# A change to a kernel

A Trainium2 kernel in raw Bass. Each change is traced through the code before it is run; then its result is given, and at the end why.

## The inputs

From the reference program:

~~~python
kernel_name = 'mk_perceiver_d1_seqx_r4_4c530e'
~~~

The reference program's inputs, by name, type and shape:

~~~text
x: float32 [32, 32, 256]
ctx_1024: float32 [32, 257, 256]
L0_xattn_Wq: float32 [256, 1024]
L0_xattn_Wkv: float32 [256, 2048]
L0_xattn_Wout: float32 [1024, 256]
L0_xattn_bout: float32 [256]
L0_attn_Wqkv: float32 [768, 256]
L0_attn_bqkv: float32 [768]
L0_attn_gq: float32 [256]
L0_attn_gk: float32 [256]
L0_attn_Wout: float32 [256, 256]
L0_attn_bout: float32 [256]
L0_attn_gout: float32 [256]
L0_ffn_packed_weight: int32 [16384]
L0_ffn_weight_scale: float32 [1]
L0_ffn_bias: float32 [256]
~~~

## The kernel

This version passes the check below. Parts that the changes do not touch are left out, as marked.

~~~python
from contextlib import ExitStack
import numpy as np
import concourse.bass as bass
from concourse import mybir
P = 128
D = 256
KD = D // P
BATCH, NQ, NKV = 32, 32, 257
TILES = BATCH * NQ // P
TB = P // NQ
H, DH = 16, 64
INNER = H * DH
HP = H // 2
GQ = 8
G = NQ // GQ
M = NKV // NQ + 1
MR = M * GQ
# ... lines 18 to 20 left out
KVW = P + HH
SCALE = float(DH) ** -0.5
LN_EPS, RMS_EPS, LIN_EPS = 1e-5, 1.1920929e-07, 1e-6
# ... lines 24 to 39 stand in the diff
C_SIN = C_COS + D
C_EYE = C_SIN + D
C_ABSENT = C_EYE + GQ
C_B = C_ABSENT + G * M
# ... lines 44 to 48 left out
def constants():
# ... lines 50 to 60 left out
    c[:, C_EYE:C_EYE + GQ] = p[:, None] % GQ == np.arange(GQ)[None, :]
    absent = np.zeros((P, G, M), np.float32)
    absent[:, :, M - 1] = NEG
    absent[p % GQ == 0, 0, M - 1] = 0.0
    c[:, C_ABSENT:C_ABSENT + G * M] = absent.reshape(P, G * M)
# ... lines 66 to 68 left out
def build(nc, a, out):
    with ExitStack() as ctx:
        def sb(name, shape, dt=F32):
            return ctx.enter_context(nc.sbuf_tensor(name, shape, dt))
        def ps(name):
            return ctx.enter_context(nc.psum_tensor(name, [P, 512], F32))
# ... lines 75 to 79 left out
        eye8 = const[:, C_EYE:C_EYE + GQ]
        absent = const[:, C_ABSENT:C_ABSENT + G * M]
        of_batch = const[:, C_B:C_B + TB]
# ... lines 83 to 89 stand in the diff
        sw = sb("sw", [P, KD, 3 * D])
        sbias = sb("sbias", [P, 3 * D])
        gains = sb("gains", [P, 2 * D])
# ... lines 93 to 109 left out
        ln_stats = sb("ln_stats", [P, 6])
        ln_mv = sb("ln_mv", [P, 2])
        ln_var = sb("ln_var", [P, 1])
# ... lines 113 to 119 stand in the diff
        sc_max = sb("sc_max", [P, TB * G])
        sc_off = sb("sc_off", [P, TB * G, M])
        expd = sb("expd", [P, TB * G, M])
        sc_sum = sb("sc_sum", [P, TB * G])
        sc_inv = sb("sc_inv", [P, TB * G])
        prob = sb("prob", [P, TB * G, M])
        spread = sb("spread", [P, TB * G, M - 1, GQ])
        prob9 = sb("prob9", [TB, TB, H])
        prob_t = sb("prob_t", [P, 2 * TB, P])
# ... lines 129 to 135 stand in the diff
        b_mv = sb("b_mv", [P, 2])
        b_var = sb("b_var", [P, 1])
        b_rstd = sb("b_rstd", [P, 1])
# ... lines 139 to 176 left out
        f_q = sb("f_q", [P, D])
        f_r = sb("f_r", [P, D])
        f_i = sb("f_i", [P, D], BF16)
# ... lines 180 to 193 stand in the diff
            y_filled y_set y_sq_set y_mean_set y_rinv_set y_g_set x2_set x2_b_set
            f_stats_set f_mv_set f_var_set f_rstd_set f_xn_set amax_set amax_g_set act_inv_set act_scale_set
            dq_set dq_w_set f_q_set f_r_set f_i_set f_t_filled f_t_set f_filled x3_set out_stored""".split()
# ... lines 197 to 199 left out
        def _(sp):
            def load_keys_t(t):
                sp.dma_start(keys_t[:, :, :, 0:NKV].rearrange("p k b j -> p (k b) j"),
                             a["ctx_t"][t]).then_inc(s["keys_t_in"], 16)
            def load_keys(t):
                sp.dma_start(keys[:, :, :, :], a["ctx_k"][t]).then_inc(s["keys_in"], 16)
                sp.dma_start(key9[:, :], a["ctx_9"][t]).then_inc(s["keys_in"], 16)
            def broadcast(o, name, w, done):
                sp.dma_start(o, a[name].rearrange("(o n) -> o n", o=1).to_broadcast([P, w])).then_inc(s[done], 16)
            x_v = a["x"].rearrange("(t p) d -> p t d", p=P)
            wq_v = a["wq"].rearrange("(k p) n -> p k n", p=P)
            sp.dma_start(x_all[:, 0, :], x_v[:, 0, :]).then_inc(s["x0_in"], 16)
            sp.dma_start(const[:, 0:P], a["const"][:, 0:P]).then_inc(s["ident_in"], 16)
# ... lines 213 to 222 stand in the diff
            load_keys(0)
            broadcast(bo[:, :], "bo", D, "bo_in")
            sp.dma_start(wv[:, :, :], a["wv"].rearrange("(k p) n -> p k n", p=P)).then_inc(s["wv_in"], 16)
            sp.dma_start(wo[:, :, :], a["wo"].rearrange("(c p) n -> p c n", p=P)).then_inc(s["wo_in"], 16)
# ... lines 227 to 229 left out
            sp.dma_start(sw[:, :, :], a["swqkv_t"].rearrange("(k p) n -> p k n", p=P)).then_inc(s["self_in"], 16)
            sp.dma_start(swo[:, :, :], a["swo_t"].rearrange("(k p) n -> p k n", p=P)).then_inc(s["self_in"], 16)
# ... lines 232 to 235 left out
            sp.dma_start(packed[:, :, :], a["packed_t"].rearrange("(k p) n -> p k n", p=P)).then_inc(s["ffn_in"], 16)
            def stores(t):
# ... lines 238 to 246 stand in the diff
            step(0, False)
            with sp.Fori(1, TILES - 1) as t:
# ... lines 249 to 251 left out
            sp.wait_ge(s["out_stored"], 16 * TILES)
        @block.tensor
        def _(pe):
            mm = nc.tensor.matmul
            def ring_job(n, phase, c):
                if isinstance(n, int) and n + c < RING:
# ... lines 258 to 264 stand in the diff
                last.then_inc(s["xn_t_filled"], 1)
            def q_jobs(t, n, phase):
                pe.wait_ge(s["xn_t_set"], t + 1)
                for j in range(J_Q):
                    if isinstance(t, int) and t == 0:
                        pe.wait_ge(s[f"wq{j}_in"], 16)
                    bank = ring_job(n, phase, j)
                    for c in range(4):
                        hp = 4 * j + c
                        for k in range(KD):
# ... lines 275 to 320 stand in the diff
                for k in range(KD):
# ... lines 322 to 345 stand in the diff
                            for half in range(2):
                                h = 2 * (4 * j + c) + half
                                last = mm(bank[half * DH:(half + 1) * DH, c * P:(c + 1) * P],
                                          wv[:, k, h * DH:(h + 1) * DH],
# ... lines 350 to 362 stand in the diff
                    last = nc.tensor.transpose(ps_z[:, k * P:(k + 1) * P], b_xn[:, k * P:(k + 1) * P], ident)
                last.then_inc(s["b_xn_t_filled"], 1)
            def back_qkv(u):
                pe.wait_ge(s["b_xn_t_set"], u + 1)
                for bank, at, width, filled in ((ps_x, 0, 2 * D, "qk_filled"), (ps_y, 2 * D, D, "v_filled")):
                    for k in range(KD):
                        last = mm(bank[:, 0:width], b_xn_t[:, k, :], sw[:, k, at:at + width],
                                  start=(k == 0), stop=(k == KD - 1))
                    last.then_inc(s[filled], 1)
            def back_kv(u, more=True):
                pe.wait_ge(s["mix9_set"], u + 2 if more else u + 1)
                pe.wait_ge(s["feat_set"], 2 * u + 2)
                pe.wait_ge(s["v_of_set"], u + 1)
                for k in range(KD):
                    nc.tensor.transpose(ps_z[:, k * P:(k + 1) * P], feat[:, k * P:(k + 1) * P], ident)
                    kf = feat[:, D + k * P:D + (k + 1) * P]
                    mm((ps_x, ps_y)[k][:, :], kf, v_of[:, :, k * P:(k + 1) * P], start=True, stop=True)
                    last = mm(ps_z[:, D + k * TB:D + (k + 1) * TB], kf, of_batch, start=True, stop=True)
                last.then_inc(s["kv_filled"], 1)
            def back_num(u):
                pe.wait_ge(s["qf_t_set"], u + 1)
                pe.wait_ge(s["state_set"], 4 * u + 4)
                for k in range(KD):
                    for b in range(TB):
                        last = mm(ps_x[b * NQ:(b + 1) * NQ, k * KVW:(k + 1) * KVW], qf_t[:, k, b * NQ:(b + 1) * NQ],
                                  state[:, k, b, :], start=True, stop=True)
                last.then_inc(s["num_filled"], 1)
            def back_lin(u):
                pe.wait_ge(s["lin_set"], u + 1)
                for k in range(KD):
                    last = nc.tensor.transpose(ps_z[:, k * P:(k + 1) * P], lin[:, k * P:(k + 1) * P], ident)
                last.then_inc(s["lin_t_filled"], 1)
            def back_out(u):
                pe.wait_ge(s["lin_t_set"], u + 1)
                for k in range(KD):
                    last = mm(ps_y[:, 0:D], lin_t[:, k, :], swo[:, k, :], start=(k == 0), stop=(k == KD - 1))
                last.then_inc(s["y_filled"], 1)
            def back_quant(u):
                pe.wait_ge(s["f_i_set"], u + 1)
                for k in range(KD):
                    last = nc.tensor.transpose(ps_z[:, k * 64:(k + 1) * 64].bitcast(BF16),
                                               f_i[:, k * P:(k + 1) * P], ident16[:, :])
                last.then_inc(s["f_t_filled"], 1)
            def back_ffn(u):
                pe.wait_ge(s["f_t_set"], u + 1)
                for k in range(KD):
                    last = mm(ps_x[:, 0:D], f_t[:, k, :], fw[:, k, :], start=(k == 0), stop=(k == KD - 1))
# ... lines 410 to 470 stand in the diff
            pe.wait_ge(s["self_in"], 16 * 7)
            pe.wait_ge(s["ident16_set"], 1)
            pe.wait_ge(s["fw_set"], 1)
# ... lines 474 to 478 left out
            back_qkv(u)
            back_kv(u, more=False)
# ... lines 481 to 486 left out
        def _(act):
            def copy(o, i):
                return nc.scalar.activation(o, i, ACT.Copy)
            def drain(n, c, o, i):
                act.wait_ge(s["ring_filled"], n + (c + 1))
                copy(o, i).then_inc(s["ring_drained"], 1)
# ... lines 493 to 506 stand in the diff
            def drain_mix(n, phase, jobs):
                for j in jobs:
# ... lines 509 to 516 stand in the diff
                copy(mix9[:, :, :, :], ps_z[:, 0:KD * TB * H]).then_inc(s["mix9_set"], 1)
            def back_xn(u):
                act.wait_ge(s["b_xn_t_filled"], u + 1)
                copy(b_xn_t[:, :, :], ps_z[:, 0:D]).then_inc(s["b_xn_t_set"], 1)
            def back_squares(u):
                act.wait_ge(s["qk_set"], u + 1)
                for i in range(2):
                    if i:
                        act.wait_ge(s["sq_set"], 2 * u + 1)
                    elif not (isinstance(u, int) and u == 0):
                        act.wait_ge(s["sq_set"], 2 * u)
                    nc.scalar.activation(junk[:, :], qk[:, i * D:(i + 1) * D], ACT.Square,
                                         accum_out=sq[:, i:i + 1]).then_inc(s["sq_set"], 1)
            def back_qf(u):
                act.wait_ge(s["kv_filled"], u + 1)
                copy(qf_t[:, :, :], ps_z[:, 0:D]).then_inc(s["qf_t_set"], 1)
            def back_lin(u):
                act.wait_ge(s["lin_t_filled"], u + 1)
                copy(lin_t[:, :, :], ps_z[:, 0:D]).then_inc(s["lin_t_set"], 1)
            def back_y(u):
                act.wait_ge(s["y_set"], u + 1)
                nc.scalar.activation(junk_y[:, :], y[:, :], ACT.Square, accum_out=y_sq[:, :]).then_inc(s["y_sq_set"], 1)
            def back_quant(u):
                act.wait_ge(s["f_t_filled"], u + 1)
# ... lines 541 to 586 stand in the diff
            step(TILES - 1, False, True)
            u = TILES - 1
            for stage in (back_xn, back_squares, back_qf, back_lin, back_y, back_quant):
                stage(u)
        @block.vector
        def _(dve):
# ... lines 593 to 598 left out
            def normalise(t1, src, mv, rstd, rstd_s, o, o_s):
                dve.wait_ge(s[rstd_s], t1)
                V.tensor_scalar(o, src, mv[:, 0:1], rstd[:, 0:1], ALU.subtract, ALU.mult).then_inc(s[o_s], 1)
            def front_moments(t):
                stats_s, count = ("ln_stats_first", t + 1) if isinstance(t, int) else ("ln_stats_set", t - 1)
                moments(x_all[:, t, :], ln_stats, stats_s, count, ln_mv, "ln_mv_set")
            def front_norm(t):
# ... lines 606 to 619 stand in the diff
                dve.wait_ge(s["sc_set"], TB * t + TB)
                V.tensor_tensor(sc[:, :, :].rearrange("p (b g) m -> p b (g m)", b=TB),
                                sc[:, :, :].rearrange("p (b g) m -> p b (g m)", b=TB),
                                absent.unsqueeze(1).to_broadcast([P, TB, G * M]), ALU.add).then_inc(s["sc_added"], 1)
                dve.wait_ge(s["sc_added"], t + 1)
                V.tensor_reduce(sc_max[:, :], sc[:, :, :], X, ALU.max).then_inc(s["max_set"], 1)
                dve.wait_ge(s["max_set"], t + 1)
                V.tensor_tensor(sc_off[:, :, :], sc[:, :, :],
                                sc_max[:, :].unsqueeze(2).to_broadcast([P, TB * G, M]), ALU.subtract)\
                    .then_inc(s["off_set"], 1)
            def softmax_prob(t):
                dve.wait_ge(s["exp_set"], t + 1)
                V.tensor_reduce(sc_sum[:, :], expd[:, :, :], X, ALU.add).then_inc(s["sum_set"], 1)
                dve.wait_ge(s["sum_set"], t + 1)
                V.reciprocal(sc_inv[:, :], sc_sum[:, :]).then_inc(s["inv_set"], 1)
                dve.wait_ge(s["inv_set"], t + 1)
                V.tensor_tensor(prob[:, :, :], expd[:, :, :],
                                sc_inv[:, :].unsqueeze(2).to_broadcast([P, TB * G, M]), ALU.mult)\
                    .then_inc(s["prob_set"], 1)
                dve.wait_ge(s["prob_set"], t + 1)
                for j in range(2):
                    at = slice(8 * j, 8 * j + 8)
                    V.tensor_tensor(spread[:, at, :, :],
# ... lines 643 to 660 stand in the diff
            def back_norm(u):
                normalise(u + 1, x1[:, :], b_mv, b_rstd, "b_rstd_set", b_xn[:, :], "b_xn_set")
            def back_bias(u):
                dve.wait_ge(s["qk_filled"], u + 1)
                V.tensor_tensor(qk[:, :], ps_x[:, :], sbias[:, 0:2 * D], ALU.add).then_inc(s["qk_set"], 1)
# ... lines 666 to 668 left out
                V.tensor_tensor(v[:, :], ps_y[:, 0:D], sbias[:, 2 * D:3 * D], ALU.add).then_inc(s["v_set"], 1)
            def back_rope(u):
# ... lines 671 to 673 left out
                V.tensor_tensor(roped[:, :].rearrange("p (n two) -> p n two", two=2),
                                r_a[:, :].rearrange("p (n two) -> p n two", two=2),
                                rb[:, :, ::-1], ALU.add).then_inc(s["roped_set"], 1)
# ... lines 677 to 681 left out
            def back_state(u):
                dve.wait_ge(s["kv_filled"], u + 1)
                for k in range(KD):
                    V.tensor_tensor(state[:, k, :, 0:P], (ps_x, ps_y)[k][:, :].rearrange("p (b e) -> p b e", b=TB),
# ... lines 686 to 707 left out
                V.tensor_tensor(y[:, :], ps_y[:, 0:D], sbo[:, :], ALU.add).then_inc(s["y_set"], 1)
# ... lines 709 to 718 left out
            def back_quant(u):
# ... lines 720 to 732 left out
                V.tensor_scalar(f_r[:, :], f_q[:, :], 127.0, ROUND, ALU.min, ALU.add).then_inc(s["f_r_set"], 1)
# ... lines 734 to 736 left out
                V.tensor_scalar(f_i[:, :], f_r[:, :], -ROUND, None, ALU.add).then_inc(s["f_i_set"], 1)
            def back_x3(u):
                dve.wait_ge(s["f_filled"], u + 1)
                dve.wait_ge(s["dq_w_set"], u + 1)
                dve.wait_ge(s["x2_b_set"], u + 1)
                if not (isinstance(u, int) and u == 0):
# ... lines 743 to 777 stand in the diff
            V.tensor_copy(ident16[:, :], ident).then_inc(s["ident16_set"], 1)
            dve.wait_ge(s["ffn_in"], 48)
            for c in range(4):
                V.tensor_scalar(codes[:, :, c, :], packed[:, :, :], 2 * c, 3, ALU.logical_shift_right,
                                ALU.bitwise_and).then_inc(s["codes_set"], 1)
            dve.wait_ge(s["codes_set"], 4)
            V.tensor_scalar(fw[:, :, :].rearrange("p k n -> p (k n)"), codes[:, :, :, :].rearrange("p k c n -> p (k c n)"),
                            -1.0, None, ALU.add).then_inc(s["fw_set"], 1)
            dve.wait_ge(s["self_in"], 16 * 7)
            dve.wait_ge(s["rope_set"], 5)
# ... lines 788 to 794 left out
        def _(pool):
            g = nc.gpsimd
            def rsqrt(t1, o, o_s, mean, mean_s, src, src_s, count, eps, n=1):
                pool.wait_ge(s[src_s], count * t1)
                g.tensor_tensor(mean, src, eps[:, 0:n], ALU.add).then_inc(s[mean_s], 1)
# ... lines 800 to 804 left out
            def add_mix9(t, drained):
                pool.wait_ge(s["mix9_set"], t + 1)
                pool.wait_ge(s["ring_drained"], drained)
                for k in range(KD):
                    at = mix[:, k, :, 0, :, 0]
                    ins = g.tensor_tensor(at, at, mix9[:, k, :, :], ALU.add)
                ins.then_inc(s["mix_set"], 1)
            def residual(t):
                if not (isinstance(t, int) and t == 0):
                    pool.wait_ge(s["x1_set"], t)
                g.tensor_tensor(x_bo[:, :], x_all[:, t, :], bo[:, :], ALU.add).then_inc(s["x_bo_set"], 1)
# ... lines 816 to 829 left out
            def back_f(u):
                rsqrt(u + 1, f_rstd[:, :], "f_rstd_set", f_var[:, :], "f_var_set", f_mv[:, 1:2], "f_mv_set",
                      1, ln_eps)
                pool.wait_ge(s["x2_set"], u + 1)
# ... lines 834 to 845 stand in the diff
                add_mix9(t, n + J_MIX // 2)
                if back:
                    back_y(u)
                    back_f(u)
            g.memset(minus_half[:, :], -0.5).then_inc(s["half_set"], 1)
            g.memset(ln_eps[:, :], LN_EPS).then_inc(s["half_set"], 1)
            g.memset(rms_eps[:, :], RMS_EPS * D).then_inc(s["half_set"], 1)
# ... lines 853 to 862 stand in the diff
            pool.wait_ge(s["bo_in"], 16)
            step(0, True, False)
# ... lines 865 to 867 left out
            for i in range(2):
                half = slice(i * D, (i + 1) * D)
                g.tensor_tensor(rope_a[:, half], gains[:, half], const[:, C_COS:C_COS + D], ALU.mult)\
                    .then_inc(s["rope_set"], 1)
                g.tensor_tensor(rope_b[:, half], gains[:, half], const[:, C_SIN:C_SIN + D], ALU.mult)\
                    .then_inc(s["rope_set"], 1)
            g.tensor_tensor(gout[:, :], gout[:, :], const[:, C_ROOT:C_ROOT + 1].to_broadcast([P, D]), ALU.mult)\
                .then_inc(s["rope_set"], 1)
            pool.wait_ge(s["rope_set"], 5)
# ... lines 877 to 911 left out
~~~

## The check

Each version is built for the chip and then run in the instruction-level simulator with its race detector on. The run must end, and the outputs must be finite and agree with the reference within bounds. A version can fail by a data race, a semaphore race, a deadlock, NaN or inf, wrong values, a read of memory that it has not written, or a refusal by the build. The simulator fills memory that was never written with NaN and refuses most reads of bytes that still belong to an earlier tile.

## Change 1, to the kernel above

~~~diff
--- before.py
+++ after.py
@@ -24,16 +24,20 @@
 NEG = -1e30
 ROUND = float(3 << 22)
 F32 = mybir.dt.float32
+F32R = mybir.dt.float32r
 BF16 = mybir.dt.bfloat16
 I32 = mybir.dt.int32
 ALU = mybir.AluOpType
 ACT = mybir.ActivationFunctionType
 X = mybir.AxisListType.X
 RING = 3
-J_Q, J_QT, J_MIX, J_V, J_O = 2, 8, 8, 2, 1
-FRONT = J_Q + J_QT
-STEP = FRONT + J_MIX + J_V + J_O
+J_Q, J_MIX, J_V = 2, 8, 2
+STEP = J_Q + J_MIX + J_V
 assert STEP % RING == 0
+VRING = 2
+J_S, J_PT, J_QT = TB, 2, 16
+VSTEP = J_S + J_PT + J_QT
+assert VSTEP % VRING == 0 and J_QT % VRING == 0
 C_ID = 0
 C_BD = C_ID + P
 C_COS = C_BD + P
@@ -83,7 +87,7 @@
         of_head = const[:, C_H:C_H + HH]
         ident16 = sb("ident16", [P, P], BF16)
         wq = sb("wq", [P, KD, INNER])
-        wk = sb("wk", [P, H, D])
+        wk_hl = sb("wk_hl", [P, H, D], F32R)
         wv = sb("wv", [P, KD, INNER])
         wo = sb("wo", [P, HP, D])
         bo = sb("bo", [P, D])
@@ -113,7 +117,7 @@
         ln_rstd = sb("ln_rstd", [P, 1])
         xn = sb("xn", [P, D])
         xn_t = sb("xn_t", [P, KD, P])
-        q_t = sb("q_t", [P, HP, P])
+        q_hl = sb("q_hl", [P, H, 2, P], F32R)
         qt = sb("qt", [P, KD, TB * G, H, GQ])
         masked = sb("masked", [P, 2, G * M, GQ])
         sc = sb("sc", [P, TB * G, M])
@@ -129,7 +133,7 @@
         mix9 = sb("mix9", [P, KD, TB, H])
         mix = sb("mix", [P, KD, TB, G, H, GQ])
         att_t = sb("att_t", [P, HP, P])
-        o_raw = sb("o_raw", [P, D])
+        wk_raw = mix[:, 0, :, :, :, :].rearrange("p b g h q -> p (b g h q)").rearrange("p (c d) -> p c d", c=HP)
         x_bo = sb("x_bo", [P, D])
         x1 = sb("x1", [P, D])
         b_stats = sb("b_stats", [P, 6])
@@ -180,14 +184,14 @@
         f_t = sb("f_t", [P, KD, P], BF16)
         x3 = sb("x3", [P, D])
         ring = [ps(f"ring{i}") for i in range(RING)]
-        ps_s = [ps(f"ps_s{i}") for i in range(2)]
+        vring = [ps(f"vring{i}") for i in range(VRING)]
         ps_x, ps_y, ps_z = ps("ps_x"), ps("ps_y"), ps("ps_z")
         names = """x0_in x_in ident_in const_in wq0_in wq1_in wk_in wv_in wo_in bo_in self_in ffn_in keys_t_in keys_in
-            zeros_set pads_set half_set ident16_set rope_set codes_set fw_set
+            wk_hi_set wk_lo_set pads_set half_set ident16_set rope_set codes_set fw_set
             ln_stats_first ln_stats_set ln_mv_set ln_var_set ln_rstd_set xn_set xn_t_filled xn_t_set
-            ring_filled ring_drained
-            scores_filled masked_set scores_drained sc_set sc_added max_set off_set exp_set sum_set inv_set prob_set spread_set
-            prob9_filled prob9_set prob_t_filled prob_t_set mix9_filled mix9_set mix_set x_bo_set x1_set
+            ring_filled ring_drained vring_filled vring_drained q_hi_set q_lo_set qt_half_set o_filled
+            sc_set sc_added max_set off_set exp_set sum_set inv_set prob_set spread_set
+            prob9_filled prob9_set mix9_filled mix9_set mix_set x_bo_set x1_set
             b_stats_first b_stats_set b_mv_set b_var_set b_rstd_set b_xn_set b_xn_t_filled b_xn_t_set
             qk_filled v_filled qk_set v_set sq_set sq_mean_set sq_rinv_set r_a_set r_b_set roped_set feat_set v_of_set
             kv_filled qf_t_set state_set num_filled den_set den_inv_set lin_set lin_t_filled lin_t_set
@@ -213,10 +217,7 @@
             for j in range(J_Q):
                 cols = slice(j * INNER // J_Q, (j + 1) * INNER // J_Q)
                 sp.dma_start(wq[:, :, cols], wq_v[:, :, cols]).then_inc(s[f"wq{j}_in"], 16)
-            for half in range(2):
-                rows = slice(half * DH, (half + 1) * DH)
-                sp.dma_start(wk[rows, half:H:2, :],
-                             a["wk_t"].rearrange("(c r) d -> r c d", r=P)[rows, :, :]).then_inc(s["wk_in"], 16)
+            sp.dma_start(wk_raw, a["wk_t"].rearrange("(c r) d -> r c d", r=P)).then_inc(s["wk_in"], 16)
             sp.dma_start(const[:, P:C_W], a["const"][:, P:C_W]).then_inc(s["const_in"], 16)
             load_keys_t(0)
             sp.dma_start(x_all[:, 1:TILES, :], x_v[:, 1:TILES, :]).then_inc(s["x_in"], 16)
@@ -238,9 +239,9 @@
                 sp.wait_ge(s["x3_set"], t + 1)
                 sp.dma_start(out[t], x3[:, :]).then_inc(s["out_stored"], 16)
             def step(t, back):
-                sp.wait_ge(s["scores_filled"], TB * t + TB)
+                sp.wait_ge(s["vring_filled"], VSTEP * t + (J_QT + J_S))
                 load_keys_t(t + 1)
-                sp.wait_ge(s["ring_filled"], STEP * t + FRONT + FRONT + J_MIX)
+                sp.wait_ge(s["ring_filled"], STEP * t + (J_Q + J_Q + J_MIX))
                 load_keys(t + 1)
                 if back:
                     stores(t - 1)
@@ -258,7 +259,11 @@
                     return ring[(phase + c) % RING]
                 pe.wait_ge(s["ring_drained"], n + (c - RING + 1))
                 return ring[(phase + c) % RING]
-            def transpose_xn(t, first=False):
+            def vring_job(vn, c):
+                if not (isinstance(vn, int) and vn + c < VRING):
+                    pe.wait_ge(s["vring_drained"], vn + (c - VRING + 1))
+                return vring[c % VRING]
+            def transpose_xn(t):
                 pe.wait_ge(s["xn_set"], t + 1)
                 for k in range(KD):
                     last = nc.tensor.transpose(ps_z[:, k * P:(k + 1) * P], xn[:, k * P:(k + 1) * P], ident)
@@ -275,46 +280,45 @@
                             last = mm(bank[:, c * P:(c + 1) * P], wq[:, k, hp * P:(hp + 1) * P], xn_t[:, k, :],
                                       start=(k == 0), stop=(k == KD - 1))
                     last.then_inc(s["ring_filled"], 1)
-            def qt_jobs(n, phase, jobs):
+            def qt_jobs(t, n, vn, jobs):
                 for j in jobs:
-                    heads, k = j // KD, j % KD
-                    bank = ring_job(n, phase, J_Q + j)
-                    pe.wait_ge(s["ring_drained"], n + 1 + (4 * heads + 3) // 8)
-                    for c in range(4):
-                        h = 4 * heads + c
-                        last = mm(bank[:, c * P:(c + 1) * P], wk[:, h, k * P:(k + 1) * P], q_t[:, h // 2, :],
+                    pair, k = j // KD, j % KD
+                    bank = vring_job(vn, j)
+                    pe.wait_ge(s["ring_drained"], n + (pair // 4 + 1))
+                    pe.wait_ge(s["q_lo_set"], 2 * J_Q * t + 2 * (pair // 4 + 1))
+                    for e in range(2):
+                        h = 2 * pair + e
+                        last = mm(bank[:, e * D:(e + 1) * D], wk_hl[:, h, k * P:(k + 1) * P], q_hl[:, h, :, :],
                                   start=True, stop=True)
-                    last.then_inc(s["ring_filled"], 1)
-            def scores(t, batches):
+                    last.then_inc(s["vring_filled"], 1)
+            def scores(t, vn, batches):
                 for b in batches:
                     if b == 0:
                         pe.wait_ge(s["keys_t_in"], 16 * t + 16)
-                    if b >= 2:
-                        pe.wait_ge(s["scores_drained"], TB * t + b - 1)
-                    elif not (isinstance(t, int) and t == 0):
-                        pe.wait_ge(s["prob_t_set"], 2 * t + b - 1)
+                        pe.wait_ge(s["vring_drained"], vn)
+                    bank = vring[b] if b < VRING else vring_job(vn, b)
                     for g in range(G):
                         for k in range(KD):
-                            last = mm(ps_s[b % 2][:, g * MR:(g + 1) * MR],
+                            last = mm(bank[:, g * MR:(g + 1) * MR],
                                       qt[:, k, b * G + g, :, :].rearrange("p h q -> p (h q)"),
                                       keys_t[:, k, b, :].rearrange("p (m q) -> p m q", m=M)[:, :, g * GQ:(g + 1) * GQ],
                                       start=(k == 0), stop=(k == KD - 1))
-                    last.then_inc(s["scores_filled"], 1)
-            def transpose_prob(t):
+                    last.then_inc(s["vring_filled"], 1)
+            def transpose_prob(t, vn):
                 if not (isinstance(t, int) and t == 0):
                     pe.wait_ge(s["b_xn_t_set"], t)
                 pe.wait_ge(s["prob_set"], t + 1)
                 mm(ps_z[0:TB, 0:H], prob[:, 0:TB * G:G, M - 1], ident[:, 0:P:GQ], start=True, stop=True)\
                     .then_inc(s["prob9_filled"], 1)
-                for j in range(2):
+                for j in range(J_PT):
                     pe.wait_ge(s["spread_set"], 2 * t + j + 1)
-                    pe.wait_ge(s["scores_drained"], TB * t + 3 + j)
+                    bank = vring_job(vn, J_S + j)
                     for c in range(4):
                         pair = 4 * j + c
-                        last = nc.tensor.transpose(ps_s[j][:, c * P:(c + 1) * P],
+                        last = nc.tensor.transpose(bank[:, c * P:(c + 1) * P],
                                                    spread[:, 2 * pair:2 * pair + 2, :, :].rearrange("p g m r -> p (g m r)"),
                                                    ident)
-                    last.then_inc(s["prob_t_filled"], 1)
+                    last.then_inc(s["vring_filled"], 1)
             def mix9_job(t):
                 pe.wait_ge(s["prob9_set"], t + 1)
                 pe.wait_ge(s["keys_in"], 32 * t + 32)
@@ -322,24 +326,28 @@
                     last = mm(ps_z[:, k * TB * H:(k + 1) * TB * H], key9[:, k * P:(k + 1) * P],
                               prob9[:, :, :], start=True, stop=True)
                 last.then_inc(s["mix9_filled"], 1)
-            def mix_jobs(t, n, phase, jobs):
+            def mix_jobs(t, n, vn, phase, front, jobs):
                 for j in jobs:
                     b2, k, half = mix_part(j)
                     rows = slice(half * 64, half * 64 + 64)
                     bank = ring_job(n, phase, j)
-                    pe.wait_ge(s["prob_t_set"], 2 * t + 1 + b2)
+                    if front and j == 1:
+                        pe.wait_ge(s["q_lo_set"], 2 * J_Q * t + 2 * J_Q + 1)
+                    if front and j == 2:
+                        pe.wait_ge(s["q_lo_set"], 2 * J_Q * t + 2 * J_Q + 3)
+                    pe.wait_ge(s["vring_drained"], vn + (J_S + 1 + b2))
                     for c in range(4):
                         b, g2 = 2 * b2 + c // 2, c % 2
                         last = mm(bank[:, c * P:(c + 1) * P], keys[rows, b, g2, k * P:(k + 1) * P],
                                   prob_t[rows, 2 * b + g2, :], start=True, stop=True)
                     last.then_inc(s["ring_filled"], 1)
-            def value_jobs(t, n, phase):
+            def value_jobs(t, n, phase, jobs):
                 pe.wait_ge(s["mix_set"], t + 1)
                 pe.wait_ge(s["ring_drained"], n)
                 if isinstance(t, int) and t == 0:
                     pe.wait_ge(s["wv_in"], 16)
                     pe.wait_ge(s["wo_in"], 16)
-                for j in range(J_V):
+                for j in jobs:
                     bank = ring_job(n, phase, j)
                     for c in range(4):
                         for k in range(KD):
@@ -350,13 +358,14 @@
                                           mix[:, k, :, :, h, :].rearrange("p b g q -> p (b g) q"),
                                           start=(k == 0), stop=(k == KD - 1), skip_group_check=True)
                     last.then_inc(s["ring_filled"], 1)
-            def out_job(n, phase, part):
+            def out_job(t, n, part):
                 pe.wait_ge(s["ring_drained"], n - J_V + 1 + part)
+                if part == 0 and not (isinstance(t, int) and t == 0):
+                    pe.wait_ge(s["y_set"], t)
                 for c in range(4 * part, 4 * part + 4):
-                    last = mm(ring[phase % RING][:, 0:D], att_t[:, c, :], wo[:, c, :],
-                              start=(c == 0), stop=(c == HP - 1))
+                    last = mm(ps_y[:, 0:D], att_t[:, c, :], wo[:, c, :], start=(c == 0), stop=(c == HP - 1))
                 if part:
-                    last.then_inc(s["ring_filled"], 1)
+                    last.then_inc(s["o_filled"], 1)
             def back_xn(u):
                 pe.wait_ge(s["b_xn_set"], u + 1)
                 for k in range(KD):
@@ -410,61 +419,69 @@
                 last.then_inc(s["f_filled"], 1)
             def step(t, front, back):
                 u = t - 1
-                n, phase = STEP * t + FRONT, FRONT
-                scores(t, (0, 1))
+                n, vn, phase = STEP * t + J_Q, VSTEP * t + J_QT, J_Q
+                scores(t, vn, (0, 1))
                 if front:
                     transpose_xn(t + 1)
-                scores(t, (2,))
+                scores(t, vn, (2,))
                 if back:
                     if front:
                         pe.wait_ge(s["xn_t_set"], t + 2)
                     back_xn(u)
-                if front:
-                    scores(t, (3,))
+                scores(t, vn, (3,))
+                if front:
                     q_jobs(t + 1, n, phase)
-                    if back:
-                        back_qkv(u)
-                    qt_jobs(n, phase, range(0, 4))
-                    if not back:
-                        pe.wait_ge(s["xn_t_set"], t + 2)
-                    transpose_prob(t)
-                    qt_jobs(n, phase, range(4, 6))
-                    mix9_job(t)
-                    qt_jobs(n, phase, range(6, J_QT))
-                    n, phase = n + FRONT, phase + FRONT
-                    if back:
-                        back_kv(u)
-                    mix_jobs(t, n, phase, range(0, 3))
-                else:
-                    scores(t, (3,))
+                if back:
                     back_qkv(u)
-                    transpose_prob(t)
-                    mix9_job(t)
-                    mix_jobs(t, n, phase, range(0, 2))
+                elif front:
+                    pe.wait_ge(s["xn_t_set"], t + 2)
+                transpose_prob(t, vn)
+                mix9_job(t)
+                nq, vq = n, vn + (J_S + J_PT)
+                if front:
+                    n, phase = n + J_Q, phase + J_Q
+                mix_jobs(t, n, vn, phase, front, range(0, 5))
+                if front:
+                    qt_jobs(t + 1, nq, vq, range(0, 2))
+                if back:
                     back_kv(u)
-                    mix_jobs(t, n, phase, range(2, 3))
+                mix_jobs(t, n, vn, phase, front, range(5, 6))
+                if front:
+                    qt_jobs(t + 1, nq, vq, range(2, 4))
+                mix_jobs(t, n, vn, phase, front, range(6, 7))
                 if back:
                     back_num(u)
-                mix_jobs(t, n, phase, range(3, 5))
+                if front:
+                    qt_jobs(t + 1, nq, vq, range(4, 6))
+                mix_jobs(t, n, vn, phase, front, range(7, 8))
+                if front:
+                    qt_jobs(t + 1, nq, vq, range(6, 8))
                 if back:
                     back_lin(u)
-                mix_jobs(t, n, phase, range(5, J_MIX))
+                value_jobs(t, n + J_MIX, phase + J_MIX, (0,))
+                if front:
+                    qt_jobs(t + 1, nq, vq, range(8, 10))
                 if back:
                     back_out(u)
-                value_jobs(t, n + J_MIX, phase + J_MIX)
-                out_job(n + J_MIX + J_V, phase + J_MIX + J_V, 0)
+                value_jobs(t, n + J_MIX, phase + J_MIX, (1,))
+                if front:
+                    qt_jobs(t + 1, nq, vq, range(10, 12))
+                out_job(t, n + J_MIX + J_V, 0)
+                if front:
+                    qt_jobs(t + 1, nq, vq, range(12, 14))
                 if back:
                     back_quant(u)
-                out_job(n + J_MIX + J_V, phase + J_MIX + J_V, 1)
+                out_job(t, n + J_MIX + J_V, 1)
+                if front:
+                    qt_jobs(t + 1, nq, vq, range(14, 16))
                 if back:
                     back_ffn(u)
             pe.wait_ge(s["ident_in"], 16)
             transpose_xn(0)
             q_jobs(0, 0, 0)
-            pe.wait_ge(s["wk_in"], 32)
-            pe.wait_ge(s["zeros_set"], 2)
-            qt_jobs(0, 0, range(J_QT))
-            pe.wait_ge(s["ring_drained"], FRONT)
+            pe.wait_ge(s["wk_hi_set"], 4)
+            pe.wait_ge(s["wk_lo_set"], 4)
+            qt_jobs(0, 0, 0, range(J_QT))
             pe.wait_ge(s["pads_set"], 1)
             pe.wait_ge(s["const_in"], 16)
             step(0, True, False)
@@ -493,14 +510,22 @@
             def drain_xn(t):
                 act.wait_ge(s["xn_t_filled"], t + 1)
                 copy(xn_t[:, :, :], ps_z[:, 0:D]).then_inc(s["xn_t_set"], 1)
-            def drain_q(n, phase):
-                for j in range(J_Q):
-                    drain(n, j, q_t[:, 4 * j:4 * j + 4, :], ring[(phase + j) % RING][:, :])
-            def drain_qt(n, phase, jobs):
+            def drain_q(n, phase, jobs):
                 for j in jobs:
-                    heads, k = j // KD, j % KD
-                    drain(n, J_Q + j, qt[:, k, :, 4 * heads:4 * heads + 4, :].rearrange("p g h q -> p h g q"),
-                          ring[(phase + J_Q + j) % RING][:, :].rearrange("p (h g q) -> p h g q", h=4, q=GQ))
+                    act.wait_ge(s["ring_filled"], n + (j + 1))
+                    for to, done in ((0, "q_hi_set"), (1, "ring_drained")):
+                        for e in range(2):
+                            half = e ^ to
+                            last = copy(q_hl[half * DH:(half + 1) * DH, 8 * j + e:8 * j + 8:2, 0, :],
+                                        ring[(phase + j) % RING][e * DH:(e + 1) * DH, :])
+                        last.then_inc(s[done], 1)
+            def drain_qt(vn, jobs):
+                for j in jobs:
+                    pair, k = j // KD, j % KD
+                    act.wait_ge(s["vring_filled"], vn + (j + 1))
+                    copy(qt[:, k, :, 2 * pair:2 * pair + 2, :].rearrange("p g h q -> p h g q"),
+                         vring[j % VRING][:, :].rearrange("p (h s g q) -> p h s g q", h=2, s=2, q=GQ)[:, :, 1])\
+                        .then_inc(s["qt_half_set"], 1)
             def exponentials(t):
                 act.wait_ge(s["off_set"], t + 1)
                 nc.scalar.activation(expd[:, :, :], sc_off[:, :, :], ACT.Exp, scale=SCALE).then_inc(s["exp_set"], 1)
@@ -509,8 +534,8 @@
                     b2, k, half = mix_part(j)
                     drain(n, j, mix[:, k, 2 * b2:2 * b2 + 2, half:G:2, :, :].rearrange("p b g h q -> p b g (h q)"),
                           ring[(phase + j) % RING][:, :].rearrange("p (b g n) -> p b g n", b=2, g=2))
-            def drain_values(n, phase):
-                for j in range(J_V):
+            def drain_values(n, phase, jobs):
+                for j in jobs:
                     drain(n, j, att_t[:, 4 * j:4 * j + 4, :], ring[(phase + j) % RING][:, :])
             def drain_mix9(t):
                 act.wait_ge(s["mix9_filled"], t + 1)
@@ -541,46 +566,57 @@
                 copy(f_t[:, :, :], ps_z[:, 0:P].bitcast(BF16)).then_inc(s["f_t_set"], 1)
             def step(t, front, back):
                 u = t - 1
-                n, phase = STEP * t + FRONT, FRONT
+                n, vq, phase = STEP * t + J_Q, VSTEP * t + (J_QT + J_S + J_PT), J_Q
                 if front:
                     drain_xn(t + 1)
                 if back:
                     back_xn(u)
-                if front:
-                    drain_q(n, phase)
                 exponentials(t)
                 if front:
-                    drain_qt(n, phase, range(0, 1))
-                    if back:
-                        back_squares(u)
-                    drain_qt(n, phase, range(1, 5))
-                    drain_qt(n, phase, range(5, 6))
-                    drain_mix9(t)
-                    drain_qt(n, phase, range(6, J_QT))
-                    n, phase = n + FRONT, phase + FRONT
-                    if back:
-                        back_qf(u)
-                    drain_mix(n, phase, range(0, 3))
-                else:
+                    drain_q(n, phase, range(J_Q))
+                    n, phase = n + J_Q, phase + J_Q
+                drain_mix9(t)
+                drain_mix(n, phase, range(0, 1))
+                if back:
                     back_squares(u)
-                    drain_mix9(t)
-                    drain_mix(n, phase, range(0, 1))
-                    drain_mix(n, phase, range(1, 2))
+                drain_mix(n, phase, range(1, 5))
+                if front:
+                    drain_qt(vq, range(0, 2))
+                if back:
                     back_qf(u)
-                    drain_mix(n, phase, range(2, 3))
-                drain_mix(n, phase, range(3, 5))
+                drain_mix(n, phase, range(5, 6))
+                if front:
+                    drain_qt(vq, range(2, 4))
+                drain_mix(n, phase, range(6, 7))
+                if front:
+                    drain_qt(vq, range(4, 6))
+                drain_mix(n, phase, range(7, 8))
+                if front:
+                    drain_qt(vq, range(6, 8))
                 if back:
                     back_lin(u)
-                drain_mix(n, phase, range(5, J_MIX))
+                drain_values(n + J_MIX, phase + J_MIX, (0,))
+                if front:
+                    drain_qt(vq, range(8, 10))
                 if back:
                     back_y(u)
-                drain_values(n + J_MIX, phase + J_MIX)
+                drain_values(n + J_MIX, phase + J_MIX, (1,))
+                if front:
+                    drain_qt(vq, range(10, 14))
                 if back:
                     back_quant(u)
-                drain(n + J_MIX + J_V, 0, o_raw[:, :], ring[(phase + J_MIX + J_V) % RING][:, 0:D])
-            drain_xn(0)
-            drain_q(0, 0)
-            drain_qt(0, 0, range(J_QT))
+                if front:
+                    drain_qt(vq, range(14, 16))
+            for half in range(2):
+                pairs = slice(4 * half, 4 * half + 4)
+                act.wait_ge(s["wk_in"], 16)
+                for e in range(2):
+                    rows = slice(e * DH, (e + 1) * DH)
+                    copy(wk_hl[rows, 8 * half + e:8 * half + 8:2, :], wk_raw[rows, pairs, :]).then_inc(s["wk_hi_set"], 1)
+                if half == 0:
+                    drain_xn(0)
+            drain_q(0, 0, range(J_Q))
+            drain_qt(0, range(J_QT))
             step(0, True, False)
             with act.Fori(1, TILES - 1) as t:
                 step(t, True, True)
@@ -606,14 +642,14 @@
                 if not (isinstance(t, int) and t == 0):
                     dve.wait_ge(s["xn_t_filled"], t)
                 normalise(t + 1, x_all[:, t, :], ln_mv, ln_rstd, "ln_rstd_set", xn[:, :], "xn_set")
-            def take_scores(t, batches):
+            def take_scores(t, vn, batches):
                 for b in batches:
-                    dve.wait_ge(s["scores_filled"], TB * t + b + 1)
+                    dve.wait_ge(s["vring_filled"], vn + (b + 1))
                     V.tensor_tensor(masked[:, b % 2, :, :],
-                                    ps_s[b % 2][:, 0:G * MR].rearrange("p (m r) -> p m r", r=GQ),
+                                    vring[b % VRING][:, 0:G * MR].rearrange("p (m r) -> p m r", r=GQ),
                                     eye8.unsqueeze(1).to_broadcast([P, G * M, GQ]), ALU.mult)\
-                        .then_inc(s["scores_drained"], 1)
-                    dve.wait_ge(s["scores_drained"], TB * t + b + 1)
+                        .then_inc(s["vring_drained"], 1)
+                    dve.wait_ge(s["vring_drained"], vn + (b + 1))
                     V.tensor_reduce(sc[:, b * G:(b + 1) * G, :].rearrange("p g m -> p (g m)"),
                                     masked[:, b % 2, :, :], X, ALU.add).then_inc(s["sc_set"], 1)
             def softmax_off(t):
@@ -643,18 +679,18 @@
                                     prob[:, at, 0:M - 1].unsqueeze(3).to_broadcast([P, 8, M - 1, GQ]),
                                     eye8.unsqueeze(1).unsqueeze(1).to_broadcast([P, 8, M - 1, GQ]), ALU.mult)\
                         .then_inc(s["spread_set"], 1)
-            def take_prob_t(t):
+            def take_prob_t(t, vn):
                 dve.wait_ge(s["prob9_filled"], t + 1)
                 V.tensor_tensor(prob9[:, :, :], ps_z[0:TB, 0:H].unsqueeze(1).to_broadcast([TB, TB, H]),
                                 ident[0:TB, 0:TB].unsqueeze(2).to_broadcast([TB, TB, H]), ALU.mult)\
                     .then_inc(s["prob9_set"], 1)
                 for j in range(2):
-                    dve.wait_ge(s["prob_t_filled"], 2 * t + j + 1)
-                    V.tensor_copy(prob_t[:, 4 * j:4 * j + 4, :], ps_s[j][:, :]).then_inc(s["prob_t_set"], 1)
-            def back_x1(t, drained):
+                    dve.wait_ge(s["vring_filled"], vn + (J_S + j + 1))
+                    V.tensor_copy(prob_t[:, 4 * j:4 * j + 4, :], vring[j][:, :]).then_inc(s["vring_drained"], 1)
+            def back_x1(t):
                 dve.wait_ge(s["x_bo_set"], t + 1)
-                dve.wait_ge(s["ring_drained"], drained)
-                V.tensor_tensor(x1[:, :], x_bo[:, :], o_raw[:, :], ALU.add).then_inc(s["x1_set"], 1)
+                dve.wait_ge(s["o_filled"], t + 1)
+                V.tensor_tensor(x1[:, :], ps_y[:, 0:D], x_bo[:, :], ALU.add).then_inc(s["x1_set"], 1)
                 dve.wait_ge(s["x1_set"], t + 1)
                 moments(x1[:, :], b_stats, "b_stats_first" if isinstance(t, int) else "b_stats_set",
                         (1 if t == 0 else 2) if isinstance(t, int) else t, b_mv, "b_mv_set")
@@ -743,35 +779,88 @@
                     dve.wait_ge(s["out_stored"], 16 * u)
                 V.scalar_tensor_tensor(x3[:, :], ps_x[:, 0:D], dq_w[:, 0:1], x2_b[:, :], ALU.mult, ALU.add)\
                     .then_inc(s["x3_set"], 1)
+            def q_low(t, n, phase, jobs):
+                for j in jobs:
+                    dve.wait_ge(s["q_hi_set"], J_Q * t + (j + 1))
+                    for e in range(2):
+                        rows = slice(e * DH, (e + 1) * DH)
+                        heads = slice(8 * j + e, 8 * j + 8, 2)
+                        last = V.tensor_tensor(q_hl[rows, heads, 1, :], ring[(phase + j) % RING][rows, :]
+                                        .rearrange("p (c n) -> p c n", c=4), q_hl[rows, heads, 0, :].bitcast(F32),
+                                        ALU.subtract)
+                    last.then_inc(s["q_lo_set"], 1)
+                    dve.wait_ge(s["q_lo_set"], 2 * J_Q * t + (2 * j + 1))
+                    for e in range(2):
+                        heads = slice(8 * j + e, 8 * j + 8, 2)
+                        last = V.tensor_copy(q_hl[(1 - e) * DH:(2 - e) * DH, heads, 1, :],
+                                             q_hl[e * DH:(e + 1) * DH, heads, 1, :].bitcast(F32))
+                    last.then_inc(s["q_lo_set"], 1)
+            def add_qt(t, jobs):
+                for j in jobs:
+                    pair, k = j // KD, j % KD
+                    dve.wait_ge(s["qt_half_set"], J_QT * t + (j + 1))
+                    at = qt[:, k, :, 2 * pair:2 * pair + 2, :].rearrange("p g h q -> p h g q")
+                    V.tensor_tensor(at, vring[j % VRING][:, :]
+                                    .rearrange("p (h s g q) -> p h s g q", h=2, s=2, q=GQ)[:, :, 0], at, ALU.add)\
+                        .then_inc(s["vring_drained"], 1)
             def step(t, front, back):
                 u = t - 1
-                n = STEP * (t + 1) + FRONT if front else STEP * (t + 1)
+                n, vn, phase = STEP * t + J_Q, VSTEP * t + J_QT, J_Q
                 if front:
                     front_moments(t + 1)
-                take_scores(t, (0,))
+                take_scores(t, vn, (0,))
                 if front:
                     front_norm(t + 1)
                 if back:
                     back_norm(u)
-                take_scores(t, (1, 2, 3))
+                take_scores(t, vn, (1, 2, 3))
                 softmax_off(t)
                 softmax_prob(t)
                 if back:
                     back_bias(u)
-                take_prob_t(t)
+                take_prob_t(t, vn)
+                if front:
+                    q_low(t + 1, n, phase, range(J_Q))
                 if back:
                     back_rope(u)
+                if front:
+                    add_qt(t + 1, range(0, 2))
+                if back:
                     back_state(u)
+                if front:
+                    add_qt(t + 1, range(2, 4))
+                if back:
                     back_lin(u)
+                if front:
+                    add_qt(t + 1, range(4, 10))
+                if back:
                     back_y(u)
+                if front:
+                    add_qt(t + 1, range(10, 12))
+                if back:
                     back_x2(u)
+                if front:
+                    add_qt(t + 1, range(12, 14))
+                if back:
                     back_quant(u)
-                back_x1(t, n)
+                if front:
+                    add_qt(t + 1, range(14, 16))
+                back_x1(t)
                 if back:
                     back_x3(u)
             dve.wait_ge(s["x0_in"], 16)
             front_moments(0)
             front_norm(0)
+            for half in range(2):
+                pairs = slice(4 * half, 4 * half + 4)
+                for e in range(2):
+                    rows = slice(e * DH, (e + 1) * DH)
+                    heads = slice(8 * half + e, 8 * half + 8, 2)
+                    dve.wait_ge(s["wk_hi_set"], 2 * half + e + 1)
+                    V.tensor_tensor(wk_hl[(1 - e) * DH:(2 - e) * DH, heads, :], wk_raw[rows, pairs, :],
+                                    wk_hl[rows, heads, :].bitcast(F32), ALU.subtract).then_inc(s["wk_lo_set"], 1)
+                q_low(0, 0, 0, (half,))
+            add_qt(0, range(J_QT))
             dve.wait_ge(s["const_in"], 16)
             dve.wait_ge(s["x_in"], 16)
             step(0, True, False)
@@ -834,12 +923,12 @@
                 g.tensor_tensor(x2_b[:, :], x2[:, :], fbias[:, :], ALU.add).then_inc(s["x2_b_set"], 1)
             def step(t, front, back):
                 u = t - 1
-                n = STEP * t + FRONT
+                n = STEP * t + J_Q
                 if back:
                     back_norm(u)
                 if front:
                     norm_front(t + 1)
-                    n = n + FRONT
+                    n = n + J_Q
                 residual(t)
                 if back:
                     back_rope(u)
@@ -853,10 +942,6 @@
             pool.wait_ge(s["half_set"], 3)
             norm_front(0)
             pool.wait_ge(s["ln_rstd_set"], 1)
-            g.memset(wk[64:128, 0:H:2, :], 0.0).then_inc(s["zeros_set"], 1)
-            pool.wait_ge(s["zeros_set"], 1)
-            g.memset(wk[0:64, 1:H:2, :], 0.0).then_inc(s["zeros_set"], 1)
-            pool.wait_ge(s["zeros_set"], 2)
             g.memset(keys_t[:, :, :, NKV:KEYS], 0.0).then_inc(s["pads_set"], 1)
             pool.wait_ge(s["x0_in"], 16)
             pool.wait_ge(s["x_in"], 16)
~~~

### Trace

**Step 1. Diff, hunk by hunk.**
- Constants: `J_Q, J_MIX, J_V = 2, 8, 2`, STEP = 12; VRING = 2, VSTEP = 4+2+16 = 22.
- `wk` becomes `wk_hl` F32R; `q_t` becomes `q_hl` [P,16,2,128] F32R; `o_raw` goes; `wk_raw` is a view of `mix[:, 0]`.
- PSUM: `ps_s` becomes `vring`. Semaphores: eight new names, six removed.
- SP: one DMA fills `wk_raw`; the key reloads wait on `vring_filled` and `ring_filled`.
- PE: q~ jobs, scores and transposed probabilities share `vring`; the output projection goes to `ps_y`; the step is reordered.
- ACT: `drain_q` writes the high part twice, `drain_qt` drains half a bank, the startup splits `wk`.
- DVE: `q_low`, `add_qt`, `back_x1` from `ps_y`. Pool: n uses J_Q; the zero memsets go.

**Step 2. Arithmetic of the split.** For head h with parity e, `wk_hl` rows of half e hold high (ACT) and the other half holds low (DVE). `q_hl[.., 0, :]` holds high in both halves (`half = e ^ to`), and index 1 holds low in both. The 128-row contraction gives (wk_hi+wk_lo)·q_hi in the first 128 columns and (wk_hi+wk_lo)·q_lo in the next. `drain_qt` takes s=1 and `add_qt` adds s=0. The sum is the full product. Heads agree: chunk c of job j is hp=4j+c, so heads 8j+2c+e match `8 * j + e:8 * j + 8:2`. Every writer of the two F32R tensors writes F32R; other readers bitcast to F32.

**Step 3. Is `wk_raw` legal and alive long enough?** `mix[:, 0]` has 4·4·16·8 = 2048 elements, equal to 8·256. The first write to `mix` is `drain_mix` in step 0, which needs a PE mix job. PE has passed `pe.wait_ge(s["wk_hi_set"], 4)` and `pe.wait_ge(s["wk_lo_set"], 4)`, so both readers have ended.

**Step 4. Startup.** ACT copies half 0, drains xn, copies half 1, then runs `drain_q(0)`. DVE subtracts half 0, then `q_low(.., (0,))` waits `q_hi_set` 1. ACT needs nothing of DVE's `wk_lo_set` to get there. Then come half 1, `q_low` job 1 and `add_qt(0)`. PE fills ring banks 0 and 1 without needing DVE's `wk_lo_set`. No cycle.

**Step 5. Main ring counts.** Step t has n = 12t+2, phase 2: q jobs in banks 2 and 0; mix has n = 12t+4, phase 4, so mix 0,1,2 use banks 1,2,0. Could PE overwrite a q bank that DVE still reads, since `ring_drained` comes from ACT alone? Mix 1 (bank 2) waits `q_lo_set` 4t+5, the subtraction of job 0 for t+1; mix 2 (bank 0) waits 4t+7, that of job 1. Those are exact. In step 0, q job 1 reuses bank 0; `qt_jobs(0)` has already waited `q_lo_set` 4. Values end at 12t+14 = 12(t+1)+2. At t=7, without front, mix starts at 86 = 12·7+2, which agrees.

**Step 6. vring counts.** Step t starts at vn = 22t+16: 16 at t=0, 38 at t=1, 170 at t=7. Scores take banks 0,1,0,1, prob 0,1, then 16 qt jobs from vn+6, all even starts, so `vring[j % VRING]` agrees on all engines. `pe.wait_ge(s["vring_drained"], vn)` frees both banks and also proves `qt` complete. `vring_drained` has one incrementing engine, DVE. ACT and DVE share a qt bank, but `add_qt` waits `qt_half_set` 16t+j+1. SP's 22t+20 is exactly the four scores; 12t+12 is exactly the eight mix jobs.

**Step 7. Overwrites of `q_hl`, `qt`, `prob_t`.** New `q_hl` needs q jobs that PE issues after the earlier qt jobs; the Trainium skill's TensorE page says matmuls complete in program order. New `qt` follows the scores likewise. While ACT writes the second high copy into rows 1−e, DVE reads rows e of index 0 and writes index 1: disjoint bytes. PE waits both `ring_drained` and `q_lo_set` 4t+2 or 4t+4.

**Step 8. `ps_y` reuse.** `out_job` part 0 waits `y_set` t, the DVE read for u = t−1. Nothing between its two parts writes `ps_y`. The next `back_qkv` needs `b_xn_t_set`, which descends from `x1`, so `back_x1` has read the bank. `V.tensor_tensor(x1[:, :], ps_y[:, 0:D], x_bo[:, :], ALU.add)` has one PSUM input.

**Step 9. Does a middle trip deadlock?** PE reaches mix 1 needing `q_low`; DVE reaches it after `take_prob_t`, which PE has already fed. qt 0–1 need only prob drained. `back_kv` needs rope, which precedes `add_qt` 0–1. qt 2–3 need adds 0–1; `back_state` needs `back_kv`, issued earlier. qt 4–5 need adds 2–3; `back_lin` needs `back_num`, before qt 4. qt 6–7 need adds 4–5, after DVE `back_lin`. qt 10–11 need adds 8–9, before `back_y`. qt 12–13 need adds 10–11, after `back_y`, fed by `back_out`. PE `back_quant` needs adds 12–13, whose ACT drains precede ACT `back_quant`. qt 14–15 follow. The printed order closes; `back_rope` and `back_y` interiors are partly left out.

**Step 10. ACT and DVE on one ring bank.** After `q_hi_set`, ACT's second pass reads `ring[(phase + j) % RING]` while `q_low` reads the same bank and rows. Nothing orders them. The Trainium skill's PSUM page counts even read against read as a collision on silicon. Both only read, so no value depends on the order, unless the detector counts same-bank reads as a conflict. The printed lines do not settle that, so it stays open as a B risk.

**Step 11. Operands and space.** `add_qt` has three free dimensions (h, g, q), one PSUM input. ACT and DVE move 64 partitions between starts 0 and 64; the two SBUF inputs of the `wk` subtraction start in one quadrant. PSUM is 3+2+3 = 8 banks. SBUF grows about 11 KiB; the total cannot be formed from printed lines.

**Step 12. Weighing.** Counts, bank reuse and arithmetic all close. The riskiest new access is DVE's late read of the q banks, closed against PE by the `q_lo_set` waits in `mix_jobs`. The unordered double read of step 10 is the main remaining risk, then an F32R builder rule. The forecast is a pass.

Verdict before the run: it passes the check (chance of passing: 70 in 100).

### Result

The version failed with a data race.

~~~text
PsumBankConflict: PSUM bank conflict (core 0): DVE READ(ring0) and the earlier Activation READ(ring0) both use PSUM bank 0, partitions 0-31, and nothing orders them: the earlier instruction is Activation instruction #8 and engine DVE is only synchronized with Activation instructions through #7.
Prior Instruction I-1155 : ACT Activation out=[dt.float32r@q_hl_set+262144:[[4096, 64], [512, 4], [1, 128]]] in=[dt.float32@ring0_set:[[512, 64], [1, 512]], 0, 1, 0] func=ActivationFunctionType.Copy 
Current Instruction I-1490 : DVE TensorTensor wait:S[q_hi_set]>=1 out=[dt.float32r@q_hl_set+128:[[4096, 64], [512, 4], [1, 128]]] in=[dt.float32@ring0_set:[[512, 64], [1, 512]], dt.float32@q_hl_set:[[4096, 64], [512, 4], [1, 128]]] op=AluOpType.subtract 
~~~

## Trying a fix

Step 10 found this: `q_hi_set` 1 covers Activation only through #7, so #8, ACT's second high copy, still reads ring0 in partitions 0-31 beside DVE's subtract. `q_low` has to wait for that pass's `ring_drained` increment, for both jobs.

~~~diff
--- before.py
+++ after.py
@@ -783,4 +783,5 @@
                 for j in jobs:
                     dve.wait_ge(s["q_hi_set"], J_Q * t + (j + 1))
+                    dve.wait_ge(s["ring_drained"], n + (j + 1))
                     for e in range(2):
                         rows = slice(e * DH, (e + 1) * DH)
~~~

ACT attaches `ring_drained` to the last copy of the second pass, so count n + j + 1 puts both passes before the subtraction. n is 0 at startup and 12t + 2 in a step, as on ACT. Only ACT increments the semaphore, and its q drains need nothing of the waiting `q_low`, so no cycle arises. The `vring` reads are already ordered by `qt_half_set`. What remains is a fault hidden so far, such as float32r accuracy or another bank conflict. Chance of passing: 80 in 100.

The patched version passed the check.

The run confirms that waiting for `ring_drained` at n + (j + 1) orders `q_low` behind ACT's second pass, at startup and in the steps; the patched version was not run on a chip. The patch cures the fault and keeps the split. It gives up the overlap of the subtraction with the second high copies, and leaves the `q_hi_set` wait redundant, since ACT increments `ring_drained` later.

## Why change 1 failed

The deciding rule is on the Trainium skill's PSUM page and in the message: two engines on one bank and quadrant conflict, reads included. Before the change ACT alone drained the ring banks, and `ring_drained` handed each one back to PE; DVE read `ps_s` and, for the output projection, the SBUF copy `o_raw`.

A chip could be harmed too, where the two reads overlap in time: that page measured ScalarE-read with VectorE-read raising `PSUM_COLLISION`, with wrong data. This kernel was not run on one.

The trace in hindsight. Step 10 found the exact pair and said that nothing orders it. It even cited the PSUM page on reads against reads. It then reasoned "Both only read, so no value depends on the order" and left the case open.

The PSUM page, available before the run, contradicts that. It says that colliding reads mostly return wrong data, so values do depend on the timing. The check as printed does not say whether its detector counts same-bank reads, so step 10 was right that the printed lines leave this open, but the page was reason enough to count the pair as a fault.

Step 12 is right that the `q_lo_set` waits in `mix_jobs` close the late DVE read against PE. Those waits order PE's refill of the bank and do nothing between ACT's second pass and DVE's subtraction. Step 12 named that pair as the main remaining risk and still forecast a pass, so its weighing was wrong. Step 6 had asked the right question for `vring`, where `add_qt` waits `qt_half_set`, which comes from ACT's only read of that bank for the job. The same test applied to the q banks fails, because `q_hi_set` follows only the first of two passes. The patched version passes that test, since its `ring_drained` wait follows the second.

To carry over. When a change lets two engines use one PSUM bank and quadrant, check that each access by one is ordered before or after each access by the other; two reads conflict just as a read and a write do. Where one engine drains the bank after the other, the semaphore that releases the second must follow the first engine's last access.
